# A change to a kernel

A Trainium2 kernel in raw Bass. Each change is traced through the code before it is run; then its result is given, and at the end why.

## The inputs

The reference program's inputs, by name, type and shape:

~~~text
x: float32 [64, 256, 256]
ctx_1024: float32 [64, 77, 256]
L0_attn_Wq: float32 [256, 128]
L0_attn_bq: float32 [128]
L0_attn_Wk: float32 [256, 128]
L0_attn_bk: float32 [128]
L0_attn_Wv: float32 [256, 128]
L0_attn_bv: float32 [128]
L0_attn_Wa: float32 [256, 1]
L0_attn_ba: float32 [1]
L0_attn_Wb: float32 [256, 1]
L0_attn_bb: float32 [1]
L0_attn_Wg: float32 [256, 128]
L0_attn_bg: float32 [128]
L0_attn_Wo: float32 [128, 256]
L0_attn_bo: float32 [256]
L0_ffn_clip_x: float32 [1]
L0_ffn_clip_down: float32 [1]
L0_ffn_w_gate: float32 [704, 256]
L0_ffn_w_up: float32 [704, 256]
L0_ffn_w_down: float32 [256, 704]
L1_attn_Wq: float32 [16, 16, 256]
L1_attn_bq: float32 [16, 16]
L1_attn_Wk: float32 [16, 16, 256]
L1_attn_bk: float32 [16, 16]
L1_attn_Wv: float32 [16, 16, 256]
L1_attn_bv: float32 [16, 16]
L1_attn_Wp: float32 [256, 256]
L1_attn_bp: float32 [256]
L1_xattn_Wq: float32 [256, 256]
L1_xattn_Wk: float32 [256, 256]
L1_xattn_Wv: float32 [256, 256]
L1_xattn_Wp: float32 [256, 256]
L1_xattn_focusing_factor: float32 []
L1_ffn_w_freq_real: float32 [256, 256]
L1_ffn_w_freq_imag: float32 [256, 256]
L1_ffn_bias: float32 [256]
~~~

## The kernel

This version passes the check below. Parts that the changes do not touch are left out, as marked.

~~~python
from contextlib import ExitStack
import concourse.bass as bass
from concourse import mybir
F32 = mybir.dt.float32
BF16 = mybir.dt.bfloat16
I32 = mybir.dt.int32
ALU = mybir.AluOpType
ACT = mybir.ActivationFunctionType
AX_X = mybir.AxisListType.X
RMAX = bass.bass_isa.ReduceOp.max
B = 64
T = 256
D = 256
C = 128
V = 77
I = 704
H = 16
HD = D // H
P = 128
NT = T // P
ND = D // P
NI = -(-I // P)
LASTI = I - (NI - 1) * P
PAIRS = B // 2
LEVELS = 6
KEEP = max(int(0.7 * HD), 1)
QMAX = 127.0
LN_EPS = 1e-5
EPS = 1e-6
MAGIC = 12582912.0
# ... lines 31 to 50 left out
        bq = sb("bq", [P, 1])
# ... lines 52 to 57 left out
        before = sb("before", [P, 3 * P])
# ... lines 59 to 65 left out
        xn = each("xn", [P, NT, D])
        xT = each("xT", [P, ND, T])
        cT = each("cT", [P, ND, V])
        stats = each("stats", [P, NT, 6])
        mv = each("mv", [P, NT, 2])
        rstd = each("rstd", [P, NT])
# ... lines 72 to 99 left out
        oT = each("oT", [C, T])
# ... lines 101 to 110 left out
        bank = [[ctx.enter_context(nc.psum_tensor(f"a_b{p}{k}", [P, 512], F32)) for k in range(2)]
                for p in range(CHAINS)]
# ... lines 113 to 115 left out
        s_x = [sem(f"x_in{p}") for p in range(CHAINS)]
        s_cx = [sem(f"ctx_in{p}") for p in range(CHAINS)]
        s_st = sem("stats")
        s_mv = sem("meanvar")
        s_ve = sem("vareps")
        s_rs = sem("rstd")
        s_xn = sem("xn")
        s_xbo = sem("xbo")
        s_tr = sem("xn_transposed")
        s_xT = sem("xT")
        s_cT = sem("cT")
        s_ctr = sem("ctx_transposed")
        s_pr = sem("projected")
# ... lines 129 to 168 left out
        s_P = sem("P")
# ... lines 170 to 173 left out
        s_sc = sem("scores")
        s_mx = sem("rowmax")
# ... lines 176 to 183 left out
        s_out = [sem(f"stored{p}") for p in range(CHAINS)]
# ... lines 185 to 277 left out
            def rsqrt(p, n):
                pool.wait_ge(s_mv, count(i, p, 2, n, 3))
                if n:
                    pool.wait_ge(s_xn, count(i, p, 2, n - 1, 3))
                pool.tensor_tensor(rstd[p][:, :], mv[p][:, :, 1], lneps[:, :], ALU.add).then_inc(s_ve, 1)
                pool.wait_ge(s_ve, count(i, p, 1, n, 3))
                pool.tensor_tensor(rstd[p][:, :], rstd[p][:, :], half[:, :], ALU.pow).then_inc(s_rs, 1)
# ... lines 285 to 381 left out
            def normed(dst, src, p, n):
                for t in range(NT):
                    dve.wait_ge(s_rs, count(i, p, 1, n, 3))
                    dve.tensor_scalar(dst[:, t, :], src[:, t, :], mv[p][:, t, 0:1], rstd[p][:, t:t + 1],
                                      ALU.subtract, ALU.mult).then_inc(s_xn, 1)
            def stat(src, p, n):
                for t in range(NT):
                    dve.bn_stats(stats[p][:, t, :], src[:, t, :]).then_inc(s_st, 1)
                dve.wait_ge(s_st, count(i, p, 2, n, 3))
                dve.memset(idle[p][:, :], 0.0)
                for t in range(NT):
                    dve.bn_aggr(mv[p][:, t, :], stats[p][:, t, :]).then_inc(s_mv, 1)
# ... lines 394 to 502 left out
            def turn(p, dst, src):
                for k in range(ND):
                    for t in range(NT):
                        last = pe.transpose(dst[:, k * T + t * P:k * T + (t + 1) * P],
                                            src[:, t, k * P:(k + 1) * P], ident[:, :])
                return last
# ... lines 509 to 653 left out
        down = sb("down", [P, ND, I])
# ... lines 655 to 657 left out
        bank = [ctx.enter_context(nc.psum_tensor(f"w_b{k}", [P, 512], F32)) for k in range(8)]
# ... lines 659 to 661 left out
        s_pe = sem("turned")
# ... lines 663 to 738 left out
        def turn(name, out, scale=1.0):
            def go(pe, b):
                for k in range(ND):
                    for o in range(ND):
                        last = pe.transpose(b[:, k * D + o * P:k * D + (o + 1) * P],
                                            square[name][:, o, k * P:(k + 1) * P], K.ident[:, :])
                return last
            jobs.append((go, lambda act, b: act.activation(out, b[:, :], ACT.Copy, scale=scale)))
# ... lines 747 to 807 left out
def phase_gate_up(nc, K, xn3, hs):
    with ExitStack() as ctx:
        def sb(name, shape, dt=F32):
            return ctx.enter_context(nc.sbuf_tensor("b_" + name, shape, dt))
        def sb2(name, shape, dt=F32):
            return [sb(f"{name}{p}", shape, dt) for p in range(2)]
        def sem(name):
            return ctx.enter_context(nc.semaphore("b_" + name))
        def sem2(name):
            return [sem(f"{name}{p}") for p in range(2)]
        BANKS = 3
        x = sb2("x", [P, NT, D])
        xq = sb2("xq", [P, NT, D])
        xT = sb2("xT", [P, ND, T], BF16)
# ... lines 822 to 836 left out
        s_x = sem2("x_in")
        s_q1 = sem2("clipped")
        s_q2 = sem2("rounded")
        s_tr = sem2("turned")
        s_xT = sem2("xT")
        s_gu = [sem2(f"gate_up{r}") for r in range(BANKS)]
        s_si = [sem2(f"silu{r}") for r in range(BANKS)]
        s_h = [sem2(f"h{r}") for r in range(BANKS)]
        s_pp = sem2("part")
        s_pk = sem2("peak")
        s_out = sem2("stored")
# ... lines 848 to 963 left out
def phase_self(nc, K, x2, hs, x4s):
    with ExitStack() as ctx:
        def sb(name, shape, dt=F32):
            return ctx.enter_context(nc.sbuf_tensor("c_" + name, shape, dt))
        def sb2(name, shape, dt=F32):
            return [sb(f"{name}{p}", shape, dt) for p in range(2)]
        def sem(name):
            return ctx.enter_context(nc.semaphore("c_" + name))
        def sem2(name):
            return [sem(f"{name}{p}") for p in range(2)]
        STEPS = H // 2
        NE = 4
# ... lines 976 to 978 left out
        srow = sb("srow", [P, 1, D])
        zero = sb("zero", [P, 1])
        idle = sb2("idle", [P, 1])
        h = sb2("h", [P, NI, T])
        hq = sb2("hq", [P, NI, T], BF16)
        x = sb2("x", [P, NT, D])
        x3 = sb2("x3", [P, NT, D])
        xb = sb2("xb", [P, NT, D])
        x4 = sb2("x4", [P, NT, D])
        xn = sb2("xn", [P, NT, D])
        xT = sb2("xT", [P, ND, T])
        stats = sb2("stats", [P, NT, 6])
        mv = sb2("mv", [P, NT, 2])
        rstd = sb2("rstd", [P, NT])
        qf = sb2("qf", [P, NT, D])
        Qs = sb2("Qs", [P, NT, H, P], BF16)
        Ks = sb("Ks", [P, NT, H, P], BF16)
        QS = sb2("QS", [P, H, T], BF16)
        KS = sb2("KS", [P, H, T], BF16)
        mr = sb2("mr", [P, NT, H])
        vs = sb2("vs", [P, NT, H, 32])
        E = [sb(f"E{n}", [P, 2, NT, T]) for n in range(NE)]
        MR = 6 * HD
        oT = sb2("oT", [P, 4, T])
        ro = sb2("ro", [P, NT, H])
        o = sb2("o", [P, NT, D])
        S = [ctx.enter_context(nc.psum_tensor(f"c_s{r}", [P, 1024], F32)) for r in range(2)]
        m0 = [ctx.enter_context(nc.psum_tensor(f"c_m0{p}", [P, 512], F32)) for p in range(2)]
        m1 = [ctx.enter_context(nc.psum_tensor(f"c_m1{p}", [P, 512], F32)) for p in range(2)]
# ... lines 1008 to 1010 left out
        s_h = sem2("h_in")
        s_x = sem2("x_in")
        s_h1 = sem2("h_clipped")
        s_h2 = sem2("h_rounded")
        s_hq = sem2("hq")
        s_dn = sem2("down")
        s_xs = sem2("down_scaled")
        s_x3 = sem2("x3")
        s_xb = sem2("residual_bias")
        s_bs = sem2("stats")
        s_mv = sem2("meanvar")
        s_ve = sem2("vareps")
        s_rs = sem2("rstd")
        s_xn = sem2("xn")
        s_tr = sem2("turned")
        s_xT = sem2("xT")
        s_vp = sem2("v_product")
        s_vs = sem2("v")
        s_qp = sem2("q_product")
        s_kp = sem2("k_product")
        s_qb = sem2("qk_biased")
        s_p1 = sem2("part1")
        s_r1 = sem2("rest1")
        s_p2 = sem2("part2")
        s_p3 = sem2("part3")
        s_sk = sem2("stacked")
        s_st = sem2("stack_turned")
        s_qe0 = sem2("stack_out_dve")
        s_qe1 = sem2("stack_out_act")
        s_mr = sem2("maxima_parts")
        s_s1 = [sem(f"scores_st{r}") for r in range(2)]
        s_mx = [sem(f"maxima{r}") for r in range(2)]
        s_mt = sem2("maxima_turned")
        s_qm = sem2("maxima_rows")
        s_s2 = [sem(f"scores_ts{r}") for r in range(2)]
        s_ex = [sem(f"exponentials{r}") for r in range(2)]
        s_av = [sem(f"weighted{n}") for n in range(NE)]
        s_ao = sem2("attention_out")
        s_oT = sem2("oT")
        s_ob = sem2("o_turned")
        s_ro = sem2("ro")
        s_o = sem2("o")
        s_pr = sem2("projected")
        s_x4 = sem2("x4")
        s_out = sem2("stored")
        block = ctx.enter_context(nc.Block())
        TURNS = 2
        PRE = 8
        @block.sync
        def _(sp):
            def load_h(p, b):
                sp.dma_start(h[p][:, :, :].rearrange("p j t -> p (j t)"),
                             hs[bass.ds(b, 1), :, :].rearrange("o p c -> p (o c)")).then_inc(s_h[p], 16)
            def load_x(p, b):
                sp.dma_start(x[p][:, :, :], rows(x2, b)).then_inc(s_x[p], 16)
            for p in range(2):
                load_h(p, p)
                load_x(p, p)
            with sp.Fori(0, PAIRS - 1) as i:
                for p in range(2):
                    sp.wait_ge(s_hq[p], i + 1)
                    load_h(p, 2 * i + 2 + p)
                    sp.wait_ge(s_x3[p], i + 1)
                    load_x(p, 2 * i + 2 + p)
                for p in range(2):
                    sp.wait_ge(s_x4[p], i + 1)
                    sp.dma_start(rows(x4s, 2 * i + p), x4[p][:, :, :]).then_inc(s_out[p], 16)
            for p in range(2):
                sp.wait_ge(s_x4[p], PAIRS)
# ... lines 1080 to 1085 stand in the diff
            pool.memset(half[:, :], -0.5).then_inc(s_c, 1)
            pool.memset(lneps[:, :], LN_EPS).then_inc(s_c, 1)
            for p in range(2):
                pool.memset(Qs[p][:, :, :, :], 0.0).then_inc(s_c, 1)
                pool.memset(vs[p][:, :, :, :], 0.0).then_inc(s_c, 1)
            pool.memset(Ks[:, :, :, :], 0.0).then_inc(s_c, 1)
            pool.memset(zero[:, :], 0.0).then_inc(s_c, 1)
            for p in range(2):
                pool.sem_inc(s_out[p], 16)
            pool.wait_ge(s_c, PRE)
# ... lines 1096 to 1107 stand in the diff
                pool.tensor_tensor(qh, qh, slot[0], ALU.subtract).then_inc(s_r1[p], 1)
                pool.wait_ge(s_r1[p], 2 * i + n + 1)
                pool.tensor_tensor(slot[1], qh, zero[:, :].unsqueeze(2).to_broadcast([P, NT * H, HD]),
                                   ALU.add).then_inc(s_p2[p], 1)
                pool.wait_ge(s_p2[p], 2 * i + n + 1)
# ... lines 1113 to 1175 stand in the diff
            def link(ins):
                nonlocal n
                n += 1
                ins.then_inc(s_ch, 1)
                dve.wait_ge(s_ch, n)
            dve.wait_ge(s_g, 1)
            link(dve.tensor_tensor(g[:, 1:2], g[:, 0:1], K.csig[:, 1:2], ALU.mult))
            link(dve.tensor_scalar(g[:, 1:2], g[:, 1:2], 1.0 / QMAX, None, ALU.mult))
# ... lines 1184 to 1293 stand in the diff
                for k in range(ND):
                    for t in range(NT):
                        last = pe.transpose(bank[p][:, k * T + t * P:k * T + (t + 1) * P],
                                            src[p][:, t, k * P:(k + 1) * P], K.ident[:, :])
                last.then_inc(s_tr[p], 1)
            def project(bank, p, w):
                for t in range(NT):
                    for k in range(ND):
# ... lines 1302 to 1308 stand in the diff
                    for hh in range(4):
                        for t in range(NT):
                            last = pe.transpose((m0, m1)[c % 2][p][:, :].bitcast(BF16)
# ... lines 1312 to 1416 stand in the diff
    with ExitStack() as ctx:
        def sb(name, shape, dt=F32):
            return ctx.enter_context(nc.sbuf_tensor("d_" + name, shape, dt))
        def each(name, shape, dt=F32):
            return [sb(f"{name}{p}", shape, dt) for p in range(CHAINS)]
        def sems(name):
            return [ctx.enter_context(nc.semaphore(f"d_{name}{p}")) for p in range(CHAINS)]
        KW = P + P // HD
        TURNS = 4
        SMALL = HD - KEEP
        half = sb("half", [P, NT])
        lneps = sb("lneps", [P, NT])
        idle = each("idle", [P, 1])
        x = each("x", [P, NT, D])
        x5 = each("x5", [P, NT, D])
        xb = each("xb", [P, NT, D])
        xn = each("xn", [P, NT, D])
        xT = each("xT", [P, ND, T])
        xo = each("xo", [P, NT, D])
        stats = each("stats", [P, NT, 6])
        mv = each("mv", [P, NT, 2])
        rstd = each("rstd", [P, NT])
# ... lines 1439 to 1444 left out
        kt = each("kt", [V, H, 8])
# ... lines 1446 to 1449 left out
        qt = each("qt", [P, NT * H, 8])
        qs = each("qs", [P, 4, NT])
        o = each("o", [P, NT, D])
        rz = each("rz", [P, NT, ND, P // HD])
        m0, m1 = [[ctx.enter_context(nc.psum_tensor(f"d_m{k}{p}", [P, 512], F32)) for p in range(CHAINS)]
                  for k in range(2)]
        s_c = ctx.enter_context(nc.semaphore("d_constants"))
        s_x = sems("x_in")
        s_cx = sems("ctx_in")
        s_bs = sems("stats")
        s_mv = sems("meanvar")
        s_ve = sems("vareps")
        s_rs = sems("rstd")
        s_xn = sems("xn")
        s_tr = sems("turned")
        s_xT = sems("xT")
# ... lines 1466 to 1482 left out
        s_pr = sems("projected")
        s_x5 = sems("x5")
        s_xb = sems("residual_bias")
        s_x6 = sems("result")
        s_out = sems("stored")
        block = ctx.enter_context(nc.Block())
        def y_of(p, t):
            return (m1, m0)[t][p][:, :].rearrange("p (k c) -> p k c", k=ND)
        @block.sync
        def _(sp):
            def load(p, b):
                sp.dma_start(x[p][:, :, :], rows(x4, b)).then_inc(s_x[p], 16)
# ... lines 1495 to 1497 left out
            def store(p, b):
                sp.dma_start(rows(out, b), xo[p][:, :, :]).then_inc(s_out[p], 16)
# ... lines 1500 to 1502 left out
            with sp.Fori(0, ROUNDS - 1) as i:
# ... lines 1504 to 1515 left out
            for p in range(CHAINS):
                sp.wait_ge(s_out[p], 16 * (ROUNDS + 1))
        @block.gpsimd
        def _(pool):
            pool.memset(half[:, :], -0.5).then_inc(s_c, 1)
            pool.memset(lneps[:, :], LN_EPS).then_inc(s_c, 1)
            for p in range(CHAINS):
                pool.sem_inc(s_x6[p], 1)
                pool.sem_inc(s_out[p], 16)
            pool.wait_ge(s_c, 2)
            def rsqrt(p, n):
                pool.wait_ge(s_mv[p], 4 * i + 2 * n + 2)
                if n:
                    pool.wait_ge(s_xn[p], 4 * i + 2)
                pool.tensor_tensor(rstd[p][:, :], mv[p][:, :, 1], lneps[:, :], ALU.add).then_inc(s_ve[p], 1)
                pool.wait_ge(s_ve[p], 2 * i + n + 1)
                pool.tensor_tensor(rstd[p][:, :], rstd[p][:, :], half[:, :], ALU.pow).then_inc(s_rs[p], 1)
# ... lines 1533 to 1546 left out
                def turned(p, n):
                    act.wait_ge(s_tr[p], TURNS * i + n + 1)
                    act.copy(xT[p][:, :, :], m0[p][:, :]).then_inc(s_xT[p], 1)
# ... lines 1550 to 1589 left out
            def stat(src, p, n):
                for t in range(NT):
                    dve.bn_stats(stats[p][:, t, :], src[:, t, :]).then_inc(s_bs[p], 1)
                dve.wait_ge(s_bs[p], 4 * i + 2 * n + 2)
                dve.memset(idle[p][:, :], 0.0)
                for t in range(NT):
                    dve.bn_aggr(mv[p][:, t, :], stats[p][:, t, :]).then_inc(s_mv[p], 1)
            def normed(src, p, n):
                for t in range(NT):
                    dve.wait_ge(s_rs[p], 2 * i + n + 1)
                    dve.tensor_scalar(xn[p][:, t, :], src[:, t, :], mv[p][:, t, 0:1], rstd[p][:, t:t + 1],
                                      ALU.subtract, ALU.mult).then_inc(s_xn[p], 1)
# ... lines 1602 to 1717 left out
            def turn(p, src):
                for k in range(ND):
                    for t in range(NT):
                        last = pe.transpose(m0[p][:, k * T + t * P:k * T + (t + 1) * P],
                                            src[p][:, t, k * P:(k + 1) * P], K.ident[:, :])
                last.then_inc(s_tr[p], 1)
            def project(p, w):
                for t in range(NT):
                    for k in range(ND):
                        last = pe.matmul(m1[p][:, t * D:(t + 1) * D], xT[p][:, k, t * P:(t + 1) * P],
                                         w[:, k, :], start=k == 0, stop=k == ND - 1)
                return last
# ... lines 1730 to 1789 left out
    K.hpeak = sb("hpeak", [P, 1])
    K.Wq = sb("Wq", [P, ND, D])
    K.Wk = sb("Wk", [P, ND, D])
    K.Wv = sb("Wv", [P, ND, D])
    K.Wp = sb("Wp", [P, ND, D])
    K.bq = sb("bq", [P, 1, D])
    K.bk = sb("bk", [P, 1, D])
    K.bv = sb("bv", [P, 1, D])
    K.bp = sb("bp", [P, 1, D])
    K.bf = sb("bf", [P, 1, D])
    K.Xq = sb("Xq", [P, ND, D])
    K.Xkv = sb("Xkv", [P, ND, 2 * D])
    K.Xp = sb("Xp", [P, ND, D])
    K.M = sb("M", [P, ND, D])
    K.wg = sb("wg", [P, ND, I], BF16)
    K.wu = sb("wu", [P, ND, I], BF16)
    K.wd = sb("wd", [P, NI, D], BF16)
    K.sgate = sb("sgate", [P, NI])
    K.sup = sb("sup", [P, NI])
    K.sdown = sb("sdown", [P, ND])
    K.srep = sb("srep", [P, ND, P])
    K.srow = sb("srow", [P, 1, D])
    K.clip = sb("clip", [P, 2])
    K.cexp = sb("cexp", [P, 2])
    K.csig = sb("csig", [P, 2])
    K.focus = sb("focus", [P, 1])
    K.rank = sb("rank", [P, 1, D], I32)
    K.magic = sb("magic", [P, 1])
    K.eps = sb("eps", [P, 1])
    K.one77 = sb("one77", [P, 1])
    K.heads = sb("heads", [P, P // HD, 1])
    K.blocks = sb("blocks", [P, P // HD, HD])
def build(nc, A, out):
    x2 = nc.dram_tensor("x2_scratch", (B, T, D), F32, kind="Internal").ap()
    xn3 = nc.dram_tensor("xn3_scratch", (B, T, D), F32, kind="Internal").ap()
    x4 = nc.dram_tensor("x4_scratch", (B, T, D), F32, kind="Internal").ap()
    hs = nc.dram_tensor("h_scratch", (B, P, NI * T), F32, kind="Internal").ap()
    numbers = range(min(nc.free_semaphores), max(nc.free_semaphores) + 1)
    with ExitStack() as ctx:
        def sb(name, shape, dt=F32):
            return ctx.enter_context(nc.sbuf_tensor("k_" + name, shape, dt))
        K = Kept()
        K.ident = sb("ident", [P, P])
        K.identb = sb("identb", [P, P], BF16)
        K.peak = sb("peak", [P, 1])
# ... lines 1835 to 1877 left out
~~~

## The check

Each version is built for the chip and then run in the instruction-level simulator with its race detector on. The run must end, and the outputs must be finite and agree with the reference within bounds. A version can fail by a data race, a semaphore race, a deadlock, NaN or inf, wrong values, a read of memory that it has not written, or a refusal by the build. The simulator fills memory that was never written with NaN and refuses most reads of bytes that still belong to an earlier tile. The race detector takes semaphore waits and drains, with what follows from them, as order. Queue order serves between TensorE's matmuls and transposes, except in the row-tile case below; on another engine it does not order a compute instruction's write after an earlier compute instruction's read, whatever the distance. It also counts as data races, when nothing orders them, two engines on one PSUM bank and 32-partition quadrant, reads included; two matmuls from different row tiles of one tiling mode into one bank and quadrant; and two Pool instructions in which different Q7 cores both read or both write the same 16 partitions, the cores being counted from each operand's start partition. A wait on an engine's compute instruction covers its earlier compute instructions. Most reads of SBUF or PSUM bytes last written under another tensor's name are refused, padding included.

## Change 1, to the kernel above

~~~diff
--- before.py
+++ after.py
@@ -1080,6 +1080,13 @@
                 sp.dma_start(rows(x4s, 2 * (PAIRS - 1) + p), x4[p][:, :, :]).then_inc(s_out[p], 16)
             for p in range(2):
                 sp.wait_ge(s_out[p], 16 * (PAIRS + 1))
+        def steps(engine, step):
+            step(0, 0, None, 0)
+            with engine.Fori(0, PAIRS - 1) as i:
+                step(1, i, 0, i)
+                step(0, i + 1, 1, i)
+            step(1, PAIRS - 1, 0, PAIRS - 1)
+            step(None, 0, 1, PAIRS - 1)
         @block.gpsimd
         def _(pool):
             pool.partition_all_reduce(g[:, 0:1], K.hpeak[:, :], P, RMAX).then_inc(s_g, 1)
@@ -1096,12 +1103,12 @@
             pool.memset(Ks[:, :, :, MR:MR + 3], 1.0).then_inc(s_c, 1)
             for p in range(2):
                 pool.memset(vs[p][:, :, :, HD:HD + 1], 1.0).then_inc(s_c, 1)
-            def rsqrt(p):
+            def rsqrt(p, i):
                 pool.wait_ge(s_mv[p], 2 * i + 2)
                 pool.tensor_tensor(rstd[p][:, :], mv[p][:, :, 1], lneps[:, :], ALU.add).then_inc(s_ve[p], 1)
                 pool.wait_ge(s_ve[p], i + 1)
                 pool.tensor_tensor(rstd[p][:, :], rstd[p][:, :], half[:, :], ALU.pow).then_inc(s_rs[p], 1)
-            def parts(p, stack, n, a, b, c):
+            def parts(p, i, stack, n, a, b, c):
                 qh = qf[p][:, :, :].rearrange("p t (h e) -> p (t h) e", h=H)
                 slot = [stack[:, :, :, s * HD:(s + 1) * HD].rearrange("p t h e -> p (t h) e") for s in (a, b, c)]
                 pool.wait_ge(s_p1[p], 2 * i + n + 1)
@@ -1113,63 +1120,72 @@
                 pool.tensor_tensor(slot[2], qh, slot[1], ALU.subtract).then_inc(s_p3[p], 1)
             with pool.Fori(0, PAIRS) as i:
                 for p in range(2):
-                    rsqrt(p)
-                for p in range(2):
-                    parts(p, Qs[p], 0, 0, 3, 5)
-                for p in range(2):
-                    parts(p, Ks, 1, 0, 1, 2)
-                for p in range(2):
+                    rsqrt(p, i)
+                    parts(p, i, Qs[p], 0, 0, 3, 5)
+                    parts(p, i, Ks, 1, 0, 1, 2)
                     pool.wait_ge(s_x3[p], i + 1)
                     pool.tensor_tensor(xb[p][:, :, :], x3[p][:, :, :], K.bp[:, :, :].to_broadcast([P, NT, D]),
                                        ALU.add).then_inc(s_xb[p], 1)
         @block.scalar
         def _(act):
             act.preload_act_table_set("natural_log_exp_and_others")
-            with act.Fori(0, PAIRS) as i:
-                for p in range(2):
-                    act.wait_ge(s_h2[p], i + 1)
-                    act.activation(hq[p][:, :, :], h[p][:, :, :], ACT.Identity,
-                                   bias=K.magic[:, :]).then_inc(s_hq[p], 1)
-                def turned(p, n, bank):
-                    act.wait_ge(s_tr[p], TURNS * i + n + 1)
-                    act.copy(xT[p][:, :, :], bank[p][:, :]).then_inc(s_xT[p], 1)
-                for p in range(2):
-                    turned(p, 0, m1)
-                def part1(p, stack, n):
-                    act.wait_ge(s_qb[p], 2 * i + n + 1)
-                    act.copy(stack[:, :, :, 0:HD].rearrange("p t h e -> p (t h) e"),
-                             qf[p][:, :, :].rearrange("p t (h e) -> p (t h) e", h=H)).then_inc(s_p1[p], 1)
-                def stack_out(p, n, dst):
-                    for c in (1, 3):
-                        act.wait_ge(s_st[p], 8 * i + 4 * n + c + 1)
-                        act.copy(dst[p][:, 4 * c:4 * c + 4, :], m1[p][:, :].bitcast(BF16)).then_inc(s_qe1[p], 1)
-                for p in range(2):
-                    part1(p, Qs[p], 0)
-                stack_out(0, 0, QS)
-                part1(0, Ks, 1)
-                stack_out(1, 0, QS)
-                stack_out(0, 1, KS)
-                act.wait_ge(s_st[0], 8 * i + 8)
-                act.wait_ge(s_sk[0], 4 * i + 4)
-                part1(1, Ks, 1)
-                stack_out(1, 1, KS)
-                for p in range(2):
-                    for c in range(4):
-                        act.wait_ge(s_mt[p], 4 * i + c + 1)
-                        act.copy(QS[p][MR:P, 4 * c:4 * c + 4, :],
-                                 (m0, m1)[c % 2][p][MR:P, :].bitcast(BF16)).then_inc(s_qm[p], 1)
-                for p in range(2):
-                    for u in range(STEPS):
-                        n = p * STEPS + u
-                        act.wait_ge(s_s2[u % 2], STEPS * i + n // 2 + 1)
-                        if n >= NE:
-                            act.wait_ge(s_av[n % NE], 4 * i + n // NE)
-                        act.activation(E[n % NE][:, :, :, :], S[u % 2][:, :], ACT.Exp).then_inc(s_ex[u % 2], 1)
-                    act.wait_ge(s_ao[p], i + 1)
-                    for c in range(2):
-                        act.copy(oT[p][:, 2 * c:2 * c + 2, :], (m0, m1)[c][p][:, :]).then_inc(s_oT[p], 1)
-                for p in range(2):
-                    turned(p, 1, m0)
+            def maxima_rows(p, i):
+                for c in range(4):
+                    act.wait_ge(s_mt[p], 4 * i + c + 1)
+                    act.copy(QS[p][MR:P, 4 * c:4 * c + 4, :],
+                             (m0, m1)[c % 2][p][MR:P, :].bitcast(BF16)).then_inc(s_qm[p], 1)
+            def h_integers(p, i):
+                act.wait_ge(s_h2[p], i + 1)
+                act.activation(hq[p][:, :, :], h[p][:, :, :], ACT.Identity,
+                               bias=K.magic[:, :]).then_inc(s_hq[p], 1)
+            def turned(p, i, n, bank):
+                act.wait_ge(s_tr[p], TURNS * i + n + 1)
+                act.copy(xT[p][:, :, :], bank[p][:, :]).then_inc(s_xT[p], 1)
+            def part1(p, i, stack, n):
+                act.wait_ge(s_qb[p], 2 * i + n + 1)
+                act.copy(stack[:, :, :, 0:HD].rearrange("p t h e -> p (t h) e"),
+                         qf[p][:, :, :].rearrange("p t (h e) -> p (t h) e", h=H)).then_inc(s_p1[p], 1)
+            def stack_out(p, i, n, dst):
+                for c in (1, 3):
+                    act.wait_ge(s_st[p], 8 * i + 4 * n + c + 1)
+                    act.copy(dst[p][:, 4 * c:4 * c + 4, :], m1[p][:, :].bitcast(BF16)).then_inc(s_qe1[p], 1)
+            def exponentials(p, i, us):
+                for u in us:
+                    n = p * STEPS + u
+                    act.wait_ge(s_s2[u % 2], STEPS * i + n // 2 + 1)
+                    if n >= NE:
+                        act.wait_ge(s_av[n % NE], 4 * i + n // NE)
+                    act.activation(E[n % NE][:, :, :, :], S[u % 2][:, :], ACT.Exp).then_inc(s_ex[u % 2], 1)
+            def output(p, i):
+                act.wait_ge(s_ao[p], i + 1)
+                for c in range(2):
+                    act.copy(oT[p][:, 2 * c:2 * c + 2, :], (m0, m1)[c][p][:, :]).then_inc(s_oT[p], 1)
+            def step(a, ia, b, ib):
+                first, second = a is not None, b is not None
+                if second:
+                    maxima_rows(b, ib)
+                if first:
+                    h_integers(a, ia)
+                if second:
+                    exponentials(b, ib, range(0, 4))
+                if first:
+                    turned(a, ia, 0, m1)
+                if second:
+                    exponentials(b, ib, range(4, 6))
+                if first:
+                    part1(a, ia, Qs[a], 0)
+                if second:
+                    exponentials(b, ib, range(6, 8))
+                if first:
+                    stack_out(a, ia, 0, QS)
+                    part1(a, ia, Ks, 1)
+                if second:
+                    output(b, ib)
+                if first:
+                    stack_out(a, ia, 1, KS)
+                if second:
+                    turned(b, ib, 1, m0)
+            steps(act, step)
         @block.vector
         def _(dve):
             n = 0
@@ -1184,110 +1200,113 @@
             link(dve.reciprocal(g[:, 2:3], g[:, 1:2]))
             link(dve.tensor_scalar(srow[:, 0, :], K.srow[:, 0, :], g[:, 1:2], None, ALU.mult))
             dve.wait_ge(s_c, PRE + 3)
-            def stat(src, p):
+            def rounded_h(p, i):
+                dve.wait_ge(s_h[p], 16 * i + 16)
+                dve.tensor_scalar(h[p][:, :, :], h[p][:, :, :], g[:, 2:3], QMAX, ALU.mult,
+                                  ALU.min).then_inc(s_h1[p], 1)
+                dve.wait_ge(s_h1[p], i + 1)
+                dve.tensor_scalar(h[p][:, :, :], h[p][:, :, :], -QMAX - 1.0, MAGIC, ALU.max,
+                                  ALU.add).then_inc(s_h2[p], 1)
+            def residual(p, i):
+                dve.wait_ge(s_dn[p], i + 1)
+                dve.tensor_tensor(x3[p][:, :, :], m0[p][:, :].rearrange("p (t d) -> p t d", t=NT),
+                                  srow[:, :, :].to_broadcast([P, NT, D]), ALU.mult).then_inc(s_xs[p], 1)
+                dve.wait_ge(s_xs[p], i + 1)
+                dve.wait_ge(s_x[p], 16 * i + 16)
+                dve.tensor_tensor(x3[p][:, :, :], x3[p][:, :, :], x[p][:, :, :], ALU.add).then_inc(s_x3[p], 1)
+                dve.wait_ge(s_x3[p], i + 1)
                 for t in range(NT):
-                    dve.bn_stats(stats[p][:, t, :], src[:, t, :]).then_inc(s_bs[p], 1)
+                    dve.bn_stats(stats[p][:, t, :], x3[p][:, t, :]).then_inc(s_bs[p], 1)
                 dve.wait_ge(s_bs[p], 2 * i + 2)
                 dve.memset(idle[p][:, :], 0.0)
                 for t in range(NT):
                     dve.bn_aggr(mv[p][:, t, :], stats[p][:, t, :]).then_inc(s_mv[p], 1)
-            def normed(src, p):
+            def normed(p, i):
                 for t in range(NT):
                     dve.wait_ge(s_rs[p], i + 1)
-                    dve.tensor_scalar(xn[p][:, t, :], src[:, t, :], mv[p][:, t, 0:1], rstd[p][:, t:t + 1],
+                    dve.tensor_scalar(xn[p][:, t, :], x3[p][:, t, :], mv[p][:, t, 0:1], rstd[p][:, t:t + 1],
                                       ALU.subtract, ALU.mult).then_inc(s_xn[p], 1)
-            with dve.Fori(0, PAIRS) as i:
-                for p in range(2):
-                    dve.wait_ge(s_h[p], 16 * i + 16)
-                    dve.tensor_scalar(h[p][:, :, :], h[p][:, :, :], g[:, 2:3], QMAX, ALU.mult,
-                                      ALU.min).then_inc(s_h1[p], 1)
-                for p in range(2):
-                    dve.wait_ge(s_h1[p], i + 1)
-                    dve.tensor_scalar(h[p][:, :, :], h[p][:, :, :], -QMAX - 1.0, MAGIC, ALU.max,
-                                      ALU.add).then_inc(s_h2[p], 1)
-                for p in range(2):
-                    dve.wait_ge(s_dn[p], i + 1)
-                    dve.tensor_tensor(x3[p][:, :, :], m0[p][:, :].rearrange("p (t d) -> p t d", t=NT),
-                                      srow[:, :, :].to_broadcast([P, NT, D]), ALU.mult).then_inc(s_xs[p], 1)
-                    dve.wait_ge(s_xs[p], i + 1)
-                    dve.wait_ge(s_x[p], 16 * i + 16)
-                    dve.tensor_tensor(x3[p][:, :, :], x3[p][:, :, :], x[p][:, :, :], ALU.add).then_inc(s_x3[p], 1)
-                    dve.wait_ge(s_x3[p], i + 1)
-                    stat(x3[p], p)
-                for p in range(2):
-                    normed(x3[p], p)
-                for p in range(2):
-                    dve.wait_ge(s_vp[p], i + 1)
-                    dve.tensor_tensor(vs[p][:, :, :, 0:HD],
-                                      m0[p][:, :].rearrange("p (t h e) -> p t h e", t=NT, h=H),
-                                      K.bv[:, :, :].rearrange("p o (h e) -> p o h e", h=H)
-                                      .to_broadcast([P, NT, H, HD]), ALU.add).then_inc(s_vs[p], 1)
-                def biased(p, n, bank, product, bias):
-                    dve.wait_ge(product[p], i + 1)
-                    dve.tensor_tensor(qf[p][:, :, :], bank[p][:, :].rearrange("p (t d) -> p t d", t=NT),
-                                      bias[:, :, :].to_broadcast([P, NT, D]), ALU.add).then_inc(s_qb[p], 1)
-                def copies(p, n, stack, twice, one):
-                    sl = stack[:, :, :, 0:MR].rearrange("p t h (s e) -> p (t h) s e", e=HD)
-                    if n:
-                        dve.wait_ge(s_p1[p], 2 * i + 2)
-                    else:
-                        dve.wait_ge(s_p1[p], 2 * i + 1)
-                    dve.tensor_copy(sl[:, :, twice, :], sl[:, :, 0:1, :].to_broadcast([P, NT * H, 2, HD])).then_inc(s_sk[p], 1)
-                    dve.wait_ge(s_p2[p], 2 * i + n + 1)
-                    dve.tensor_copy(sl[:, :, one[0], :], sl[:, :, one[1], :]).then_inc(s_sk[p], 1)
-                def stack_out(p, n, dst):
-                    for c in (0, 2):
-                        dve.wait_ge(s_st[p], 8 * i + 4 * n + c + 1)
-                        dve.tensor_copy(dst[p][:, 4 * c:4 * c + 4, :], m0[p][:, :].bitcast(BF16)).then_inc(s_qe0[p], 1)
-                for p in range(2):
-                    biased(p, 0, m1, s_qp, K.bq)
-                for p in range(2):
-                    copies(p, 0, Qs[p], slice(1, 3), (4, 3))
-                dve.wait_ge(s_p3[0], 2 * i + 1)
-                biased(0, 1, m0, s_kp, K.bk)
-                stack_out(0, 0, QS)
-                copies(0, 1, Ks, slice(3, 6, 2), (4, 1))
-                dve.wait_ge(s_p3[1], 2 * i + 1)
-                biased(1, 1, m0, s_kp, K.bk)
-                stack_out(1, 0, QS)
-                stack_out(0, 1, KS)
-                copies(1, 1, Ks, slice(3, 6, 2), (4, 1))
-                stack_out(1, 1, KS)
-                for p in range(2):
-                    for u in range(STEPS):
-                        n = p * STEPS + u
-                        dve.wait_ge(s_s1[u % 2], STEPS * i + n // 2 + 1)
-                        dve.tensor_reduce(mr[p][:, :, 2 * u:2 * u + 2].rearrange("p t h -> p h t"),
-                                          S[u % 2][:, :].rearrange("p (h t s) -> p h t s", h=2, t=NT),
-                                          axis=AX_X, op=ALU.max, negate=True).then_inc(s_mx[u % 2], 1)
-                    for r in range(2):
-                        dve.wait_ge(s_mx[r], STEPS * i + 4 * p + 4)
-                    mcol = [Qs[p][:, :, :, MR + a] for a in range(3)]
-                    dve.tensor_copy(mcol[0], mr[p][:, :, :]).then_inc(s_mr[p], 1)
-                    dve.wait_ge(s_mr[p], 5 * i + 1)
-                    dve.tensor_tensor(mr[p][:, :, :], mr[p][:, :, :], mcol[0], ALU.subtract).then_inc(s_mr[p], 1)
-                    dve.wait_ge(s_mr[p], 5 * i + 2)
-                    dve.tensor_copy(mcol[1], mr[p][:, :, :]).then_inc(s_mr[p], 1)
-                    dve.wait_ge(s_mr[p], 5 * i + 3)
-                    dve.tensor_tensor(mr[p][:, :, :], mr[p][:, :, :], mcol[1], ALU.subtract).then_inc(s_mr[p], 1)
-                    dve.wait_ge(s_mr[p], 5 * i + 4)
-                    dve.tensor_copy(mcol[2], mr[p][:, :, :]).then_inc(s_mr[p], 1)
-                for p in range(2):
-                    dve.wait_ge(s_ob[p], i + 1)
-                    ob = [b[p][:, :].rearrange("p (h r) -> p h r", r=32) for b in (m0, m1)]
-                    for t in range(NT):
-                        dve.reciprocal(ro[p][:, t, :], ob[t][:, :, HD]).then_inc(s_ro[p], 1)
-                    dve.wait_ge(s_ro[p], 2 * i + 2)
-                    for t in range(NT):
-                        dve.tensor_tensor(o[p][:, t, :].rearrange("p (h e) -> p h e", h=H), ob[t][:, :, 0:HD],
-                                          ro[p][:, t, :].unsqueeze(2).to_broadcast([P, H, HD]),
-                                          ALU.mult).then_inc(s_o[p], 1)
-                for p in range(2):
-                    dve.wait_ge(s_pr[p], i + 1)
-                    dve.wait_ge(s_xb[p], i + 1)
-                    dve.wait_ge(s_out[p], 16 * i + 16)
-                    dve.tensor_tensor(x4[p][:, :, :], m1[p][:, :].rearrange("p (t d) -> p t d", t=NT),
-                                      xb[p][:, :, :], ALU.add).then_inc(s_x4[p], 1)
+            def values(p, i):
+                dve.wait_ge(s_vp[p], i + 1)
+                dve.tensor_tensor(vs[p][:, :, :, 0:HD],
+                                  m0[p][:, :].rearrange("p (t h e) -> p t h e", t=NT, h=H),
+                                  K.bv[:, :, :].rearrange("p o (h e) -> p o h e", h=H)
+                                  .to_broadcast([P, NT, H, HD]), ALU.add).then_inc(s_vs[p], 1)
+            def biased(p, i, bank, product, bias):
+                dve.wait_ge(product[p], i + 1)
+                dve.tensor_tensor(qf[p][:, :, :], bank[p][:, :].rearrange("p (t d) -> p t d", t=NT),
+                                  bias[:, :, :].to_broadcast([P, NT, D]), ALU.add).then_inc(s_qb[p], 1)
+            def copies(p, i, n, stack, twice, one):
+                sl = stack[:, :, :, 0:MR].rearrange("p t h (s e) -> p (t h) s e", e=HD)
+                dve.wait_ge(s_p1[p], 2 * i + n + 1)
+                dve.tensor_copy(sl[:, :, twice, :], sl[:, :, 0:1, :].to_broadcast([P, NT * H, 2, HD])).then_inc(s_sk[p], 1)
+                dve.wait_ge(s_p2[p], 2 * i + n + 1)
+                dve.tensor_copy(sl[:, :, one[0], :], sl[:, :, one[1], :]).then_inc(s_sk[p], 1)
+            def stack_out(p, i, n, dst):
+                for c in (0, 2):
+                    dve.wait_ge(s_st[p], 8 * i + 4 * n + c + 1)
+                    dve.tensor_copy(dst[p][:, 4 * c:4 * c + 4, :], m0[p][:, :].bitcast(BF16)).then_inc(s_qe0[p], 1)
+            def maxima(p, i, us):
+                for u in us:
+                    n = p * STEPS + u
+                    dve.wait_ge(s_s1[u % 2], STEPS * i + n // 2 + 1)
+                    dve.tensor_reduce(mr[p][:, :, 2 * u:2 * u + 2].rearrange("p t h -> p h t"),
+                                      S[u % 2][:, :].rearrange("p (h t s) -> p h t s", h=2, t=NT),
+                                      axis=AX_X, op=ALU.max, negate=True).then_inc(s_mx[u % 2], 1)
+            def maxima_parts(p, i):
+                for r in range(2):
+                    dve.wait_ge(s_mx[r], STEPS * i + 4 * p + 4)
+                mcol = [Qs[p][:, :, :, MR + a] for a in range(3)]
+                dve.tensor_copy(mcol[0], mr[p][:, :, :]).then_inc(s_mr[p], 1)
+                dve.wait_ge(s_mr[p], 5 * i + 1)
+                dve.tensor_tensor(mr[p][:, :, :], mr[p][:, :, :], mcol[0], ALU.subtract).then_inc(s_mr[p], 1)
+                dve.wait_ge(s_mr[p], 5 * i + 2)
+                dve.tensor_copy(mcol[1], mr[p][:, :, :]).then_inc(s_mr[p], 1)
+                dve.wait_ge(s_mr[p], 5 * i + 3)
+                dve.tensor_tensor(mr[p][:, :, :], mr[p][:, :, :], mcol[1], ALU.subtract).then_inc(s_mr[p], 1)
+                dve.wait_ge(s_mr[p], 5 * i + 4)
+                dve.tensor_copy(mcol[2], mr[p][:, :, :]).then_inc(s_mr[p], 1)
+            def normalised(p, i):
+                dve.wait_ge(s_ob[p], i + 1)
+                ob = [b[p][:, :].rearrange("p (h r) -> p h r", r=32) for b in (m0, m1)]
+                for t in range(NT):
+                    dve.reciprocal(ro[p][:, t, :], ob[t][:, :, HD]).then_inc(s_ro[p], 1)
+                dve.wait_ge(s_ro[p], 2 * i + 2)
+                for t in range(NT):
+                    dve.tensor_tensor(o[p][:, t, :].rearrange("p (h e) -> p h e", h=H), ob[t][:, :, 0:HD],
+                                      ro[p][:, t, :].unsqueeze(2).to_broadcast([P, H, HD]),
+                                      ALU.mult).then_inc(s_o[p], 1)
+            def result(p, i):
+                dve.wait_ge(s_pr[p], i + 1)
+                dve.wait_ge(s_xb[p], i + 1)
+                dve.wait_ge(s_out[p], 16 * i + 16)
+                dve.tensor_tensor(x4[p][:, :, :], m1[p][:, :].rearrange("p (t d) -> p t d", t=NT),
+                                  xb[p][:, :, :], ALU.add).then_inc(s_x4[p], 1)
+            def step(a, ia, b, ib):
+                first, second = a is not None, b is not None
+                if first:
+                    rounded_h(a, ia)
+                    residual(a, ia)
+                    normed(a, ia)
+                    values(a, ia)
+                    biased(a, ia, m1, s_qp, K.bq)
+                    copies(a, ia, 0, Qs[a], slice(1, 3), (4, 3))
+                    dve.wait_ge(s_p3[a], 2 * ia + 1)
+                    biased(a, ia, m0, s_kp, K.bk)
+                    stack_out(a, ia, 0, QS)
+                    copies(a, ia, 1, Ks, slice(3, 6, 2), (4, 1))
+                    stack_out(a, ia, 1, KS)
+                    maxima(a, ia, range(0, 2))
+                if second:
+                    normalised(b, ib)
+                if first:
+                    maxima(a, ia, range(2, 6))
+                if second:
+                    result(b, ib)
+                if first:
+                    maxima(a, ia, range(6, 8))
+                    maxima_parts(a, ia)
+            steps(dve, step)
         @block.tensor
         def _(pe):
             def turn(p, bank, src):
@@ -1302,7 +1321,30 @@
                         last = pe.matmul(bank[p][:, t * D:(t + 1) * D], xT[p][:, k, t * P:(t + 1) * P],
                                          w[:, k, :], start=k == 0, stop=k == ND - 1)
                 return last
-            def turn_stack(p, n, stack):
+            def down(p, i):
+                pe.wait_ge(s_hq[p], i + 1)
+                for t in range(NT):
+                    for j in range(NI):
+                        last = pe.matmul(m0[p][:, t * D:(t + 1) * D], hq[p][:, j, t * P:(t + 1) * P],
+                                         K.wd[:, j, :], start=j == 0, stop=j == NI - 1)
+                last.then_inc(s_dn[p], 1)
+            def turn_norm(p, i):
+                pe.wait_ge(s_xn[p], 2 * i + 2)
+                turn(p, m1, xn)
+            def qkv(p, i):
+                pe.wait_ge(s_xT[p], TURNS * i + 1)
+                project(m0, p, K.Wv).then_inc(s_vp[p], 1)
+                project(m1, p, K.Wq).then_inc(s_qp[p], 1)
+                pe.wait_ge(s_vs[p], i + 1)
+                project(m0, p, K.Wk).then_inc(s_kp[p], 1)
+            def turn_stack(p, i, n, stack):
+                pe.wait_ge(s_p3[p], 2 * i + n + 1)
+                pe.wait_ge(s_sk[p], 4 * i + 2 * n + 2)
+                if n:
+                    pe.wait_ge(s_qe0[p], 4 * i + 2)
+                    pe.wait_ge(s_qe1[p], 4 * i + 2)
+                else:
+                    pe.wait_ge(s_qb[p], 2 * i + 2)
                 for c in range(4):
                     if c >= 2:
                         pe.wait_ge((s_qe0, s_qe1)[c % 2][p], 4 * i + 2 * n + 1)
@@ -1312,105 +1354,110 @@
                                                 [:, hh * T + t * P:hh * T + (t + 1) * P],
                                                 stack[:, t, 4 * c + hh, :], K.identb[:, :])
                     last.then_inc(s_st[p], 1)
-            with pe.Fori(0, PAIRS) as i:
-                for p in range(2):
-                    pe.wait_ge(s_hq[p], i + 1)
-                    for t in range(NT):
-                        for j in range(NI):
-                            last = pe.matmul(m0[p][:, t * D:(t + 1) * D], hq[p][:, j, t * P:(t + 1) * P],
-                                             K.wd[:, j, :], start=j == 0, stop=j == NI - 1)
-                    last.then_inc(s_dn[p], 1)
-                for p in range(2):
-                    pe.wait_ge(s_xn[p], 2 * i + 2)
-                    turn(p, m1, xn)
-                for p in range(2):
-                    pe.wait_ge(s_xT[p], TURNS * i + 1)
-                    project(m0, p, K.Wv).then_inc(s_vp[p], 1)
-                    project(m1, p, K.Wq).then_inc(s_qp[p], 1)
-                for p in range(2):
-                    pe.wait_ge(s_vs[p], i + 1)
-                    project(m0, p, K.Wk).then_inc(s_kp[p], 1)
-                for p in range(2):
-                    pe.wait_ge(s_qb[p], 2 * i + 2)
-                    pe.wait_ge(s_p3[p], 2 * i + 1)
-                    pe.wait_ge(s_sk[p], 4 * i + 2)
-                    turn_stack(p, 0, Qs[p])
-                for p in range(2):
-                    pe.wait_ge(s_p3[p], 2 * i + 2)
-                    pe.wait_ge(s_sk[p], 4 * i + 4)
-                    pe.wait_ge(s_qe0[p], 4 * i + 2)
-                    pe.wait_ge(s_qe1[p], 4 * i + 2)
-                    turn_stack(p, 1, Ks)
-                for p in range(2):
-                    pe.wait_ge(s_qe0[p], 4 * i + 4)
-                    pe.wait_ge(s_qe1[p], 4 * i + 4)
-                    for u in range(STEPS):
-                        n = p * STEPS + u
-                        gg, r = u // 2, u % 2
-                        if n >= 2:
-                            pe.wait_ge(s_mx[r], STEPS * i + n // 2)
-                        for a in range(2):
-                            for t in range(NT):
-                                last = pe.matmul(S[r][:, a * 512 + t * T:a * 512 + (t + 1) * T],
-                                                 QS[p][:, 2 * u + a, t * P:(t + 1) * P], KS[p][:, 2 * u + a, :],
-                                                 start=True, stop=True)
-                        last.then_inc(s_s1[r], 1)
-                for p in range(2):
-                    pe.wait_ge(s_mr[p], 5 * i + 5)
-                    for c in range(4):
-                        if c >= 2:
-                            pe.wait_ge(s_qm[p], 4 * i + c - 1)
-                        for hh in range(4):
-                            for t in range(NT):
-                                last = pe.transpose((m0, m1)[c % 2][p][MR:P, :].bitcast(BF16)
-                                                    [:, hh * T + t * P:hh * T + (t + 1) * P],
-                                                    Qs[p][:, t, 4 * c + hh, MR:P], K.identb[:, :])
-                        last.then_inc(s_mt[p], 1)
-                def weigh(n):
-                    p, u = n // STEPS, n % STEPS
-                    gg, r = u // 2, u % 2
-                    pe.wait_ge(s_ex[r], STEPS * i + n // 2 + 1)
+            def scores(p, i, us):
+                for u in us:
+                    n, r = p * STEPS + u, u % 2
+                    if u == 0:
+                        pe.wait_ge(s_qe0[p], 4 * i + 4)
+                        pe.wait_ge(s_qe1[p], 4 * i + 4)
+                    if u >= 2:
+                        pe.wait_ge(s_mx[r], STEPS * i + n // 2)
                     for a in range(2):
-                        j = 2 * r + a
                         for t in range(NT):
-                            last = pe.matmul((m0, m1)[gg // 2][p][32 * j:32 * j + 32, (gg % 2) * T:(gg % 2 + 1) * T],
-                                             vs[p][:, t, 4 * gg + j, :], E[n % NE][:, a, t, :],
-                                             start=t == 0, stop=t == NT - 1, skip_group_check=True)
-                    last.then_inc(s_av[n % NE], 1)
-                    if u == STEPS - 1:
-                        pe.wait_ge(s_av[n % NE], 4 * i + n // NE + 1)
-                        pe.nop().then_inc(s_ao[p], 1)
-                for n in range(2 * STEPS + 1):
-                    if n < 2 * STEPS:
-                        p, u = n // STEPS, n % STEPS
-                        gg, r = u // 2, u % 2
-                        if u == 0:
-                            pe.wait_ge(s_qm[p], 4 * i + 4)
-                        if n < 2:
-                            pe.wait_ge(s_mx[r], STEPS * i + STEPS)
-                        else:
-                            pe.wait_ge(s_ex[r], STEPS * i + n // 2)
-                        for a in range(2):
-                            for t in range(NT):
-                                last = pe.matmul(S[r][:, a * 512 + t * T:a * 512 + (t + 1) * T],
-                                                 KS[p][:, 2 * u + a, t * P:(t + 1) * P], QS[p][:, 2 * u + a, :],
-                                                 start=True, stop=True)
-                        last.then_inc(s_s2[r], 1)
-                    if n >= 1:
-                        weigh(n - 1)
-                for p in range(2):
-                    pe.wait_ge(s_oT[p], 2 * i + 2)
-                    for t in range(NT):
-                        for gg in range(4):
-                            last = pe.transpose((m0, m1)[t][p][:, gg * P:(gg + 1) * P],
-                                                oT[p][:, gg, t * P:(t + 1) * P], K.ident[:, :])
-                    last.then_inc(s_ob[p], 1)
-                for p in range(2):
-                    pe.wait_ge(s_o[p], 2 * i + 2)
-                    turn(p, m0, o)
-                for p in range(2):
-                    pe.wait_ge(s_xT[p], TURNS * i + 2)
-                    project(m1, p, K.Wp).then_inc(s_pr[p], 1)
+                            last = pe.matmul(S[r][:, a * 512 + t * T:a * 512 + (t + 1) * T],
+                                             QS[p][:, 2 * u + a, t * P:(t + 1) * P], KS[p][:, 2 * u + a, :],
+                                             start=True, stop=True)
+                    last.then_inc(s_s1[r], 1)
+            def turn_maxima(p, i):
+                pe.wait_ge(s_mr[p], 5 * i + 5)
+                for c in range(4):
+                    if c >= 2:
+                        pe.wait_ge(s_qm[p], 4 * i + c - 1)
+                    for hh in range(4):
+                        for t in range(NT):
+                            last = pe.transpose((m0, m1)[c % 2][p][MR:P, :].bitcast(BF16)
+                                                [:, hh * T + t * P:hh * T + (t + 1) * P],
+                                                Qs[p][:, t, 4 * c + hh, MR:P], K.identb[:, :])
+                    last.then_inc(s_mt[p], 1)
+            def weigh(p, i, u):
+                n, gg, r = p * STEPS + u, u // 2, u % 2
+                pe.wait_ge(s_ex[r], STEPS * i + n // 2 + 1)
+                for a in range(2):
+                    j = 2 * r + a
+                    for t in range(NT):
+                        last = pe.matmul((m0, m1)[gg // 2][p][32 * j:32 * j + 32, (gg % 2) * T:(gg % 2 + 1) * T],
+                                         vs[p][:, t, 4 * gg + j, :], E[n % NE][:, a, t, :],
+                                         start=t == 0, stop=t == NT - 1, skip_group_check=True)
+                last.then_inc(s_av[n % NE], 1)
+            def attend(p, i, us):
+                for u in us:
+                    n, r = p * STEPS + u, u % 2
+                    if u == 0:
+                        pe.wait_ge(s_qm[p], 4 * i + 4)
+                    if u < 2:
+                        pe.wait_ge(s_mx[r], STEPS * i + 4 * p + 4)
+                    else:
+                        pe.wait_ge(s_ex[r], STEPS * i + n // 2)
+                    for a in range(2):
+                        for t in range(NT):
+                            last = pe.matmul(S[r][:, a * 512 + t * T:a * 512 + (t + 1) * T],
+                                             KS[p][:, 2 * u + a, t * P:(t + 1) * P], QS[p][:, 2 * u + a, :],
+                                             start=True, stop=True)
+                    last.then_inc(s_s2[r], 1)
+                    if u >= 1:
+                        weigh(p, i, u - 1)
+            def attended(p, i):
+                weigh(p, i, STEPS - 1)
+                n = p * STEPS + STEPS - 1
+                pe.wait_ge(s_av[n % NE], 4 * i + n // NE + 1)
+                pe.nop().then_inc(s_ao[p], 1)
+            def turn_back(p, i):
+                pe.wait_ge(s_oT[p], 2 * i + 2)
+                for t in range(NT):
+                    for gg in range(4):
+                        last = pe.transpose((m0, m1)[t][p][:, gg * P:(gg + 1) * P],
+                                            oT[p][:, gg, t * P:(t + 1) * P], K.ident[:, :])
+                last.then_inc(s_ob[p], 1)
+            def turn_output(p, i):
+                pe.wait_ge(s_o[p], 2 * i + 2)
+                turn(p, m0, o)
+            def project_output(p, i):
+                pe.wait_ge(s_xT[p], TURNS * i + 2)
+                project(m1, p, K.Wp).then_inc(s_pr[p], 1)
+            def step(a, ia, b, ib):
+                first, second = a is not None, b is not None
+                if second:
+                    turn_maxima(b, ib)
+                    attend(b, ib, range(0, 2))
+                if first:
+                    down(a, ia)
+                if second:
+                    attend(b, ib, range(2, 4))
+                if first:
+                    turn_norm(a, ia)
+                if second:
+                    attend(b, ib, range(4, 6))
+                if first:
+                    qkv(a, ia)
+                if second:
+                    attend(b, ib, range(6, 8))
+                    attended(b, ib)
+                if first:
+                    turn_stack(a, ia, 0, Qs[a])
+                if second:
+                    turn_back(b, ib)
+                if first:
+                    turn_stack(a, ia, 1, Ks)
+                    scores(a, ia, range(0, 3))
+                if second:
+                    turn_output(b, ib)
+                if first:
+                    scores(a, ia, range(3, 5))
+                if second:
+                    project_output(b, ib)
+                if first:
+                    scores(a, ia, range(5, 8))
+            steps(pe, step)
 def phase_last(nc, A, K, x4, out):
     CHAINS = 4
     ROUNDS = 2 * PAIRS // CHAINS
~~~

### Trace

1. Hunks in order.
 - `steps` is added: prologue `step(0,0,None,0)`, loop pair `step(1,i,0,i)`, `step(0,i+1,1,i)`, then two tail steps.
 - Pool: `rsqrt`/`parts` take `i` and run chain by chain.
 - ACT: helpers plus `step`. The waits `s_st[0] >= 8i+8` and `s_sk[0] >= 4i+4` before `part1(1, Ks, 1)` disappear.
 - DVE: the first half of chain a is interleaved with `normalised`/`result` of chain b.
 - PE: the same split, with `S`, `E`, `Ks`, `s_s1`, `s_mx`, `s_s2`, `s_ex`, `s_av` shared by both chains. No tensor, shape or semaphore is added.

2. Counts on the shared semaphores. The chain order is (0,0),(1,0),(0,1),(1,1)…, in both first and second halves. `s_mx[r]` gains 4 per chain. `8i + n//2` with n = 8p+u is 8i+4p+u//2. First trip, chain 0, u=2: the wait is 1, the maximum of u=0. Chain 1, i=0, u=2: 5, which is four from chain 0 plus one. Last, i=31, p=1, u=7: `s_s1[1] >= 256`, the total being 32·8. `s_s2`, `s_ex` and `s_av` (4 per pair) follow the same order, so every count matches.

3. Does `scores(a)` overwrite an `S` bank that ACT still reads for chain b? For u<2 `scores` waits on no `s_ex`. The same PE stream has already run `attend(b)` u=7, whose `weigh(6)` waits `s_ex[0] >= 8i+4p+4`, and `attended`, whose `weigh(7)` waits `s_ex[1]` likewise. Both final reads are therefore finished. In the other direction, `attend` u<2 waits `s_mx[r] >= 8i+4p+4`, which is all of b's maxima. The bank hand-over is ordered both ways, so there is no PSUM collision here.

4. `E[n%4]`: chain 0 with u<4 has no `s_av` wait. The previous readers are chain 1's u=4..7 at i-1. ACT ran `output(1,i-1)` in the earlier `step(0,i,1,i-1)`; it waits `s_ao[1] >= i`, which the PE nop raises after waiting on `s_av[3] >= 4(i-1)+4`. A wait on that last matmul covers the earlier ones. For chain 1, n=8 waits `s_av[0] >= 4i+2`, the u=4 use in chain 0.

5. Does the single `Ks` lose its protection with the removed waits? Before `part1(1,i,Ks,1)` ACT has executed `stack_out(0,i,1,KS)`, whose c=3 wait is `s_st[0] >= 8i+8`: all of chain 0's transposes of `Ks`. PE waited `s_sk[0] >= 4i+4` and `s_p3[0] >= 2i+2` before those, so DVE's copies and Pool's slot reads are ordered too. Chain 0 at i+1 is protected by `s_st[1] >= 8i+8` in the same way. Pool and DVE touch the slots only after `s_p1`, which follows ACT's write. The removed waits are subsumed.

6. `Qs`, `QS`, `KS`, `vs` of one chain across iterations. `stack_out(0,i+1,0,QS)` waits `s_st[0]` from transposes issued after `attend(0,i)` on PE, so the older reads are covered. `maxima_rows` writes `QS[96:128]` after `s_mt`, which follows all of b's `scores`. `values` waits `s_vp`, after the old `weigh`. DVE's new write of `mr` follows `s_s1`, and PE had waited `s_mr >= 5i+5` earlier. `turn_stack` still carries the previous pair's maxima columns of the same chain, a per-query shift that the softmax cancels. The data there is the same as before the change.

7. `m0`/`m1` of one chain, step to step.
 - `down(0,i+1)` writes `m0[0]`. Its last reader was ACT `turned(0,i,1,m0)`, and `project_output` waited `s_xT >= 2i+2`.
 - `turn_norm` writes `m1[0]`. Its last reader was DVE `result(0,i)`, which precedes `normed` on DVE, and `s_xn` is waited.
 - `qkv`: `s_xT` releases `m1`, and `s_vs` releases `m0` for `Wk`.
 - `turn_stack` 0 waits `s_qb >= 2i+2`; 1 waits both `s_qe >= 4i+2`; `scores` waits both at 4i+4 before the next step's `turn_maxima`.
 - `weigh` follows `s_qm >= 4i+4`; `turn_back` follows `s_oT`; `turn_output` follows both `s_o`.
 
 Chains a and b hold different banks, so the interleaving adds no pair.

8. SBUF same-engine reuse, since DVE and ACT queue order is not enough. `stats`: `normed` waits `s_rs`, raised after Pool waited both `s_mv`. `ro`, `o`: `result` waits `s_pr`, after PE waited both `s_o`. `xT`, `hq`, `oT`: ACT's rewrites follow `s_tr`/`s_ao` from later PE work. `x3` and `xb`: `result(p,i)` waits `s_xb` before `residual(p,i+1)`, and Pool rewrites `xb` only after the new `s_x3`, later on DVE than the old `result`. `qf`: `biased` K waits `s_p3 >= 2i+1`; the next Q follows `stack_out(…,1,…)`, whose `s_st` carries `s_p3 >= 2i+2`.

9. Can one middle step, a=1 and b=0, stall? PE `turn_maxima(0)` meets ACT `maxima_rows`. ACT `h_integers(1)` needs only DVE `rounded_h`. PE u=0,1 with `weigh(0)` needs exp 0, then `down(1)` needs `s_hq`, already issued. ACT runs exp 0–3 as PE reaches u=3. `turn_norm` gets `s_xn` from DVE and Pool, and ACT `turned` answers. u=4,5 need exp 2,3; exp 4 needs `weigh(0)`. `qkv` needs `s_xT`, then `s_vs` from DVE. ACT `part1` comes before exp 6,7, and its `s_qb` comes from Q. PE 6,7 and `attended` follow.

10. `turn_stack` 0 uses both evacuators, which are at that place. ACT then does `part1(Ks)` and `output`, so `turn_back` gets `s_oT`. `scores(0..2)` needs maximum 0; DVE does 0,1 and then `normalised`, whose `s_ob` is already issued. `turn_output`, `scores(3,4)`, `project_output` and `scores(5..7)` alternate with maxima 2–5, `result`, maxima 6–7. Score 5 needs maximum 3, and scores 6 and 7 need 4 and 5. No cycle appears.

11. SP: does its order still fit? Iteration i loads h[0], x[0], h[1], x[1] for i+1, then waits `s_x4[0]`, `s_x4[1] >= i+1`. `x4[1,i]` is made in `step(0,i+1,1,i)`, which needs the already loaded chain 0 data. `result(0,i+1)` needs `s_out[0] >= 16i+32`, from the store of i. The tail i=31 needs no load. Pool's order (chain 0 complete, then chain 1) equals the first-half order.

12. Builder matters. The operands are those of the old loops, and helper-local `n` does not disturb `link`'s. The indices become affine in `i+1`, and SP already uses forms such as `2 * i + 2 + p`. The Trainium skill does not say anything of loop registers for such sums.

13. No fault was met. The riskiest new access is `scores(a)` u=0,1 into `S` after chain b's exponentials, closed by `pe.wait_ge(s_ex[r], STEPS * i + n // 2 + 1)` in `weigh`; next is `Ks`, closed by `act.wait_ge(s_st[p], 8 * i + 4 * n + c + 1)`. The forecast is a pass.

Verdict before the run: it passes the check (chance of passing: 88 in 100).

### Result

The version passed the check.

## Why change 1 passed

A near version failed with a data race:

~~~text
RaceCondition: Single-core race (core 0)
READ(c_KS0) without proper synchronization with prior op WRITE(c_KS0) which is Activation instruction #2019, but this READ is only synchronized with Activation instructions through #2018.
Prior Instruction I-2868 : ACT TensorCopy wait:S[c_stack_turned0]>=8 out=[dt.bfloat16@c_KS0_set+3072:[[4096, 128], [1, 1024]]] in=[dt.bfloat16@c_m10_set:[[1024, 128], [1, 1024]]]  update:S[c_stack_out_act0]++1
[cut]
~~~

From that version to this one:

~~~diff
--- before.py
+++ after.py
@@ -1358,4 +1358,7 @@
                 for u in us:
                     n, r = p * STEPS + u, u % 2
+                    if u == 0:
+                        pe.wait_ge(s_qe0[p], 4 * i + 4)
+                        pe.wait_ge(s_qe1[p], 4 * i + 4)
                     if u >= 2:
                         pe.wait_ge(s_mx[r], STEPS * i + n // 2)
~~~

The near version breaks at the hand-over of `KS` to `scores`. For each chain and pair, ACT's `stack_out` raises `s_qe1` twice for `QS` and twice for `KS`, and DVE does the same with `s_qe0`. The last ACT copy, c=3, fills `KS` heads 12 to 15 and brings `s_qe1` to 4i+4. Inside `turn_stack` with n=1, PE waits only to 4i+3, which covers c=1.

The waits at `if u == 0:` for `4 * i + 4` close the gap. The near version lacked them. Its message names the ACT copy to `c_KS0_set+3072` after `c_stack_turned0]>=8`, that is c=3 of i=0, with the read synchronized one Activation instruction short. The reader is likely `scores` at u=6.

In `step(0, 0, None, 0)` no later ACT result reaches PE before that read. In the loop's steps `project_output` waits `s_xT`, raised by ACT after `stack_out`, so `KS` heads 12 to 15 are covered there. The old kernel held the same two waits ahead of its score loop.

The rule is the check's: a wait on an engine's compute instruction covers that one and its earlier compute instructions, so here, where no later ACT result reaches PE, the lower count leaves the last copy unordered. `S`, `E` and the single `Ks` keep their order through `s_mx`, `s_ex`, `s_av` and `s_st`.

On a chip. No chip run of this version is shown, and a pass in the simulator leaves that open.

The trace in hindsight. The forecast was right. The pass rests on steps 2 to 8, which recount the shared semaphores and bank hand-overs, and on 9 and 10 for progress.

Step 7 names the waits that mattered, "`scores` waits both at 4i+4", but only as protection of `m0` and `m1` before `turn_maxima`. The read of `KS` by `scores`, which the near version shows to be the tight one, is never closed as a write followed by a read; step 6 treats only older reads. Step 13 ranks `S` and `Ks` as riskiest instead.

Step 12 left loop registers for `i + 1` open; the build's acceptance settles that for this kernel.

To carry over. When a loop is split into helpers that are interleaved between two chains, check that each consumer still waits for the final count of every engine that fills its operand, or for an increment that follows it, first of all in the prologue step, where waits of the other chain do not run.
